# A change to a kernel

A Trainium2 kernel in raw Bass. Each change is traced through the code before it is run; then its result is given, and at the end why.

## The inputs

From the reference program:

~~~python
kernel_name = 'mk_early_fusion_d2_tok_img768_r4_0912c6'
~~~

The reference program's inputs, by name, type and shape:

~~~text
x: float32 [32, 3, 64, 64]
txt: float32 [32, 77, 192]
L0_tok_W: float32 [192, 768]
L0_tok_b: float32 [192]
L0_attn_qkv_weight: float32 [576, 192]
L0_attn_qkv_bias: float32 [576]
L0_attn_proj_weight: float32 [192, 192]
L0_attn_proj_bias: float32 [192]
L0_ffn_gate_w: float32 [8, 192]
L0_ffn_shared_gate: float32 [2, 768, 192]
L0_ffn_shared_up: float32 [2, 768, 192]
L0_ffn_shared_down: float32 [2, 192, 768]
L0_ffn_routed_gate: float32 [8, 768, 192]
L0_ffn_routed_up: float32 [8, 768, 192]
L0_ffn_routed_down: float32 [8, 192, 768]
L1_attn_W_in: float32 [192, 1548]
L1_attn_conv_w: float32 [4, 1548]
L1_attn_theta_raw: float32 [1, 1, 12, 64, 1]
L1_attn_w_int_raw: float32 [1, 1, 6, 2, 64, 1]
L1_attn_decay_slopes: float32 [12]
L1_attn_score_scale: float32 [12]
L1_attn_score_bias: float32 [12]
L1_attn_phase_scale: float32 [12]
L1_attn_gated_norm_weight: float32 [1536]
L1_attn_W_readout: float32 [12, 128, 384]
L1_attn_W_gate: float32 [192, 1536]
L1_attn_W_out: float32 [2304, 192]
L1_ffn_ln1_g: float32 [192]
L1_ffn_ln1_b: float32 [192]
L1_ffn_qkv_w: float32 [576, 192]
L1_ffn_proj_w: float32 [192, 192]
L1_ffn_proj_b: float32 [192]
L1_ffn_ln2_g: float32 [192]
L1_ffn_ln2_b: float32 [192]
L1_ffn_gate_w: float32 [8, 192]
L1_ffn_gate_b: float32 [8]
L1_ffn_w1: float32 [8, 768, 192]
L1_ffn_b1: float32 [8, 768]
L1_ffn_w2: float32 [8, 192, 768]
L1_ffn_b2: float32 [8, 192]
~~~

## The kernel

This version passes the check below. Parts that the changes do not touch are left out, as marked.

~~~python
from contextlib import ExitStack, contextmanager
import numpy as np
import concourse.bass as bass
from concourse import mybir
F32 = mybir.dt.float32
BF16 = mybir.dt.bfloat16
I32 = mybir.dt.int32
ALU = mybir.AluOpType
ACT = mybir.ActivationFunctionType
X = mybir.AxisListType.X
ds = bass.ds
B, NP_, NTXT, D = 32, 16, 77, 192
L = NP_ + NTXT
T = B * L
TP = 124
TPG = 3
SPG = 4
GT = TP * TPG
G = T // GT
NTILE = T // TP
D1 = D - 128
KP = 768
HEADS, HD = 12, 16
HID, NE = 768, 8
IC = HID // 128
assert GT == SPG * L and G * GT == T
class Core:
# ... lines 28 to 30 left out
        self.H = self.sb(ctx, "H", [TP, NTILE * D])
        self.x0 = self.sb(ctx, "x0", [128, T])
        self.x1 = self.sb(ctx, "x1", [D1, T])
        self.ident = self.sb(ctx, "ident", [128, 128])
        self.ones_row = self.sb(ctx, "ones_row", [1, 128])
        self.eps5 = self.sb(ctx, "eps5", [128, 1])
        self.eps6 = self.sb(ctx, "eps6", [128, 1])
        self.PS = ctx.enter_context(nc.psum_tensor("PS", [128, 8, 512], F32))
    def sb(self, ctx, name, shape, dt=F32):
        return ctx.enter_context(self.nc.sbuf_tensor(name, shape, dt))
    def sem(self, ctx, name):
        self.sems.append(self.nc.alloc_semaphore(name))
        return self.sems[-1]
    @contextmanager
    def phase(self):
        self.sems = []
        with ExitStack() as ctx:
            yield ctx
        for sem in self.sems:
            self.nc.gpsimd.sem_clear(sem)
        self.nc.extend_free_semaphores([sem.num for sem in self.cleared])
        self.cleared = self.sems
def embed(k, a):
# ... lines 54 to 56 left out
    with k.phase() as ctx:
# ... lines 58 to 67 left out
        with nc.Block() as block:
            @block.sync
            def _(sp):
# ... lines 71 to 75 left out
                for m in range(NPT):
                    sp.wait_ge(ev, m + 1)
                    sp.dma_start(a["h0"][8 * m:8 * m + 8, 0:NP_, :], eo[:, m, :]).then_inc(joined, 16)
                sp.wait_ge(joined, 16 * (NPT + 1))
                sp.dma_start(k.H[:, :].rearrange("p (t d) -> p t d", d=D),
                             a["h0"].rearrange("b l d -> (b l) d").rearrange("(t p) d -> p t d", p=TP)).then_inc(h_in, 16)
                sp.wait_ge(h_in, 16)
            @block.vector
            def _(v):
                v.memset(k.ones_row[:, :], 1.0).then_inc(consts, 1)
                v.memset(k.eps5[:, :], 1e-5).then_inc(consts, 1)
                v.memset(k.eps6[:, :], 1e-6).then_inc(consts, 1)
            @block.tensor
            def _(pe):
                pe.wait_ge(loaded, 64)
                pe.wait_ge(consts, 3)
                for m in range(NPT):
                    for c in range(KC):
                        pe.matmul(k.PS[:, m, 0:D], xp[:, c, m * 128:(m + 1) * 128], wp[:, c, :],
                                  start=(c == 0), stop=False)
                    pe.matmul(k.PS[:, m, 0:D], k.ones_row[:, :], bp[:, :], start=False, stop=True).then_inc(mm, 1)
            @block.scalar
            def _(act):
                for m in range(NPT):
                    act.wait_ge(mm, m + 1)
                    act.activation(eo[:, m, :], k.PS[:, m, 0:D], ACT.Copy).then_inc(ev, 1)
def layernorm(k, tag, src, keep=None, gain=None):
    nc = k.nc
    with k.phase() as ctx:
# ... lines 105 to 118 left out
        with nc.Block() as block:
            if gain:
                @block.sync
                def _(sp):
                    for n, ap in enumerate(gain):
                        sp.dma_start(gb[0:128, n:n + 1], ap[0:128, :]).then_inc(gb_in, 16)
                        sp.dma_start(gb[0:D1, n + 2:n + 3], ap[128:D, :]).then_inc(gb_in, 16)
            @block.vector
            def _(v):
                with v.Fori(0, NTILE) as t:
                    v.bn_stats(st[:, ds(t * 6, 6)], src[:, ds(t * D, D)]).then_inc(stats, 1)
                v.wait_ge(stats, NTILE)
# ... lines 131 to 133 left out
                v.reciprocal(rs[:, :], sd[:, :]).then_inc(rs_ready, 1)
# ... lines 135 to 149 left out
            def _(pe):
                if keep is not None:
                    return
                pe.sem_inc(turned, 2)
# ... lines 154 to 164 left out
            def _(act):
                act.wait_ge(aggr, NTILE)
                act.activation(sd[:, :], mv[:, :].rearrange("p (t s) -> p t s", s=2)[:, :, 1], ACT.Sqrt,
                               bias=k.eps5[0:TP, :]).then_inc(sd_ready, 1)
                if keep is not None:
                    return
                act.sem_inc(ps_free, 2)
                if gain:
                    act.wait_ge(gb_in, 64)
                with act.Fori(0, G // 2) as i:
                    for half in range(2):
                        g = i * 2 + half
                        act.wait_ge(turned, g + 3)
                        for c, (dst, n) in enumerate(((k.x0, 128), (k.x1, D1))):
                            if gain:
                                ins = act.activation(dst[:, ds(g * GT, GT)], k.PS[0:n, 2 * half + c, 0:GT], ACT.Identity,
                                                     scale=gb[0:n, 2 * c:2 * c + 1], bias=gb[0:n, 2 * c + 1:2 * c + 2])
# ... lines 182 to 184 left out
def attention(k, tag, resid, w, proj, proj_b, qk_b=None, v_b=None, smooth=False):
    nc = k.nc
    NC = HEADS // 4
    WQK = 2 * NC * 128
    WC = WQK + D
    VA = HD + 1
    with k.phase() as ctx:
        w0 = k.sb(ctx, tag + "w0", [128, WC])
        w1 = k.sb(ctx, tag + "w1", [D1, WC])
        p0 = k.sb(ctx, tag + "p0", [128, D])
        p1 = k.sb(ctx, tag + "p1", [D1, D])
        pb = k.sb(ctx, tag + "pb", [1, D])
        qkb = k.sb(ctx, tag + "qkb", [128, 2 * NC])
        vb = k.sb(ctx, tag + "vb", [1, D])
        xg0 = k.sb(ctx, tag + "xg0", [128, GT])
        xg1 = k.sb(ctx, tag + "xg1", [D1, GT])
        qT = k.sb(ctx, tag + "qT", [128, NC, GT])
        kbd = k.sb(ctx, tag + "kbd", [128, NC, SPG, 4, L])
        vo = k.sb(ctx, tag + "vo", [L, 2, HEADS, VA])
        P = k.sb(ctx, tag + "P", [L, 2, NC, 4, L])
        PT = k.sb(ctx, tag + "PT", [L, 2, NC, 4, L])
        mx = k.sb(ctx, tag + "mx", [L, 2, NC, 4])
        rz = k.sb(ctx, tag + "rz", [L, 2, HEADS])
        o = k.sb(ctx, tag + "o", [L, 2, HEADS, HD])
        oT0 = k.sb(ctx, tag + "oT0", [128, GT])
# ... lines 210 to 221 stand in the diff
                         (p1[:, :], proj[128:D, :]), (pb[:, :], proj_b)]
                if qk_b is not None:
                    loads += [(qkb[:, :], qk_b), (vb[:, :], v_b)]
                for dst, src in loads:
                    sp.dma_start(dst, src).then_inc(s["w_in"], 16)
            n_loads = 7 if qk_b is not None else 5
            def ready(e):
                e.wait_ge(s["w_in"], 16 * n_loads)
                e.wait_ge(s["prep"], 3)
                if smooth:
                    e.wait_ge(s["smoothed"], 4)
            @block.gpsimd
            def _(po):
                po.memset(kbd[:, :, :, :, :], 0.0).then_inc(s["prep"], 1)
                for half in range(2):
# ... lines 237 to 250 stand in the diff
                        v.tensor_reduce(sm[0:n, c:c + 1], xx[:, :], X, ALU.max, apply_absolute_value=True).then_inc(s["smooth_max"], 1)
                        v.tensor_reduce(sm[0:n, 2 + c:3 + c], ww[:, :], X, ALU.max, apply_absolute_value=True).then_inc(s["smooth_max"], 1)
                    v.wait_ge(s["smooth_ln"], 4)
                    for c, n in enumerate((128, D1)):
                        v.tensor_scalar(sm[0:n, 6 + c:7 + c], sm[0:n, 6 + c:7 + c], -0.65, None, ALU.mult).then_inc(s["smooth_sum"], 1)
                    v.wait_ge(s["smooth_sum"], 2)
                    for c, n in enumerate((128, D1)):
                        v.scalar_tensor_tensor(sm[0:n, 8 + c:9 + c], sm[0:n, 4 + c:5 + c], 0.35, sm[0:n, 6 + c:7 + c],
                                               ALU.mult, ALU.add).then_inc(s["smooth_sum"], 1)
                    v.wait_ge(s["smooth_exp"], 2)
                    for c, n in enumerate((128, D1)):
                        v.tensor_scalar(sm[0:n, 10 + c:11 + c], sm[0:n, 10 + c:11 + c], 4.0 / 3.0, None, ALU.mult).then_inc(s["smooth_cs"], 1)
                    v.wait_ge(s["smooth_cs"], 2)
                    for c, n in enumerate((128, D1)):
                        v.tensor_scalar(sm[0:n, 12 + c:13 + c].bitcast(I32), sm[0:n, 10 + c:11 + c].bitcast(I32),
                                        -8388608, None, ALU.bitwise_and).then_inc(s["smooth_cs"], 1)
                    v.wait_ge(s["smooth_cs"], 4)
                    for c, n in enumerate((128, D1)):
                        v.reciprocal(sm[0:n, 14 + c:15 + c], sm[0:n, 12 + c:13 + c]).then_inc(s["smooth_inv"], 1)
                    v.wait_ge(s["smooth_inv"], 2)
                    for c, (xx, ww, n) in enumerate(((k.x0, w0, 128), (k.x1, w1, D1))):
# ... lines 272 to 278 stand in the diff
                            r = slice(32 * j, 32 * j + 32)
                            dst = kbd[r, c, :, j, :]
                            src = k.PS[r, TB + c, 0:GT].rearrange("p (s l) -> p s l", s=SPG)
                            if qk_b is not None:
                                ins = v.tensor_scalar(dst, src, qkb[r, NC + c:NC + c + 1], None, ALU.add)
# ... lines 284 to 322 stand in the diff
                    act.wait_ge(s["smooth_max"], 4)
                    for c, n in enumerate((128, D1)):
                        for q in (0, 2):
                            act.activation(sm[0:n, 4 + q + c:5 + q + c], sm[0:n, q + c:q + c + 1], ACT.Ln).then_inc(s["smooth_ln"], 1)
                    act.wait_ge(s["smooth_sum"], 4)
# ... lines 328 to 334 stand in the diff
                            ins = act.activation(qT[:, c, :], k.PS[:, SB + c, 0:GT], ACT.Identity, bias=qkb[:, c:c + 1])
                        else:
                            ins = act.activation(qT[:, c, :], k.PS[:, SB + c, 0:GT], ACT.Copy)
                        ins.then_inc(s["q_ev"], 1)
                    for c in range(NC):
                        act.wait_ge(s["qk_mm"], g * 2 * NC + NC + c + 1)
                        for j in (0, 1):
                            r = slice(32 * j, 32 * j + 32)
                            dst = kbd[r, c, :, j, :]
                            src = k.PS[r, TB + c, 0:GT].rearrange("p (s l) -> p s l", s=SPG)
                            if qk_b is not None:
                                ins = act.activation(dst, src, ACT.Identity, bias=qkb[r, NC + c:NC + c + 1])
# ... lines 347 to 439 stand in the diff
    with k.phase() as ctx:
        g0 = k.sb(ctx, tag + "g0", [128, 128])
        g1 = k.sb(ctx, tag + "g1", [D1, 128])
        gbias = k.sb(ctx, tag + "gbias", [128, 1])
        b2s = k.sb(ctx, tag + "b2s", [NE, D])
        lt = k.sb(ctx, tag + "lt", [128, GT])
        big = lambda n: k.sb(ctx, tag + n, [TP, NTILE, NE])
        lg, pr, key, cand, oh1, oh2, rank = (big(n) for n in ("lg", "pr", "key", "cand", "oh1", "oh2", "rank"))
        r1 = k.sb(ctx, tag + "r1", [TP, 8, NTILE])
        cwg = k.sb(ctx, tag + "cwg", [TP, TPG, NE])
        cwT = k.sb(ctx, tag + "cwT", [NE, GT])
        w_in = k.sem(ctx, tag + "w_in")
        lt_mm = k.sem(ctx, tag + "lt_mm")
        lt_ready = k.sem(ctx, tag + "lt_ready")
# ... lines 454 to 463 left out
        n_loads = 2 + (gate_b is not None) + (b2 is not None)
        with nc.Block() as block:
            @block.sync
            def _(sp):
                sp.dma_start(g0[:, :], gate[0:128, :]).then_inc(w_in, 16)
                sp.dma_start(g1[:, :], gate[128:D, :]).then_inc(w_in, 16)
                if gate_b is not None:
                    sp.dma_start(gbias[:, :], gate_b).then_inc(w_in, 16)
                if b2 is not None:
                    sp.dma_start(b2s[:, :], b2).then_inc(w_in, 16)
            @block.tensor
            def _(pe):
# ... lines 476 to 499 left out
            def _(act):
                act.wait_ge(w_in, 16 * n_loads)
                with act.Fori(0, G) as g:
# ... lines 503 to 506 left out
                    else:
                        act.activation(lt[:, :], k.PS[:, 0, 0:GT], ACT.Copy).then_inc(lt_ready, 1)
                    act.wait_ge(l_turned, g + 2)
                    act.activation(lg[:, ds(g * TPG, TPG), :], k.PS[0:TP, 1, 0:TPG * 128].rearrange("p (t e) -> p t e", e=128)[:, :, 0:NE], ACT.Copy).then_inc(l_ready, 1)
                act.wait_ge(shifted, 1)
                act.activation(pr[:, :, :], pr[:, :, :], ACT.Exp).then_inc(exp_ready, 1)
                if b2 is None:
                    return
                with act.Fori(0, G) as g:
                    act.wait_ge(cw_turned, g + 2)
                    act.wait_ge(b_mm, g + 1)
                    act.activation(cwT[:, :], k.PS[0:NE, 2, 0:GT], ACT.Copy).then_inc(cwT_ready, 1)
            @block.vector
            def _(v):
                for sem in (lt_ready, l_ready, l_turned, cw_turned, cwT_ready, b_added, b_mm):
                    v.sem_inc(sem, 1)
# ... lines 523 to 525 left out
                def after(ins):
                    nonlocal done
                    done += 1
                    ins.then_inc(step, 1)
                    v.wait_ge(step, done)
# ... lines 531 to 538 left out
                v.tensor_tensor(pr[:, :, :], lg[:, :, :], over(r1[:, 0, :]), ALU.subtract).then_inc(shifted, 1)
# ... lines 540 to 563 left out
                with v.Fori(0, G) as g:
                    v.wait_ge(cw_turned, g + 1)
                    v.tensor_copy(cwg[:, :, :], cwv[:, ds(g * TPG, TPG), 0:NE]).then_inc(cwg_ready, 1)
# ... lines 567 to 571 left out
def experts(k, tag, cw, n_exp, up, down, gated, b1=None):
# ... lines 573 to 579 left out
    with k.phase() as ctx:
# ... lines 581 to 606 left out
        y_added = k.sem(ctx, tag + "y_added")
        N_LOADS = 4
        with nc.Block() as block:
            @block.sync
            def _(sp):
                if b1 is not None:
                    sp.dma_start(b1s[:, :], b1).then_inc(b1_in, 16)
                with sp.Fori(0, n_exp) as e:
                    sp.wait_ge(w_split, e + 1)
                    sp.dma_start(f0[:, :], up[ds(e, 1), 0:128, :].rearrange("a p n -> (a p) n")).then_inc(w_in, 16)
                    sp.dma_start(f1[0:D1, :], up[ds(e, 1), 128:D, :].rearrange("a p n -> (a p) n")).then_inc(w_in, 16)
                    sp.dma_start(f1[D1:2 * D1, :], up[ds(e, 1), 128:D, :].rearrange("a p n -> (a p) n")).then_inc(w_in, 16)
                    sp.dma_start(fd[:, :].rearrange("p (c n) -> p c n", n=D),
                                 down[ds(e, 1), :, :].rearrange("a (c p) n -> p (a c) n", p=128)).then_inc(w_in, 16)
            @block.gpsimd
            def _(po):
# ... lines 623 to 636 left out
            def _(pe):
                pe.sem_inc(down_mm, NB)
                def first(h, n, c, g):
# ... lines 640 to 662 left out
                def group(h, g, ng, before):
                    for c in range(IC):
                        first(h, ng * IC + c, c, g)
                        if c >= LAG:
                            second(h, ng * IC + (c - LAG), c - LAG, ng)
                        elif before is not None:
                            second(before, (ng - 1) * IC + (c + IC - LAG), c + IC - LAG, ng - 1)
# ... lines 670 to 690 left out
            def _(act):
# ... lines 692 to 714 left out
            def _(v):
# ... lines 716 to 731 left out
                def add(e, g, ng):
                    v.wait_ge(down_mm, ng * IC + IC + NB)
                    for j in range(TPG):
                        t = g * TPG + j
                        r = k.H[:, ds(t * D, D)]
                        v.scalar_tensor_tensor(r, k.PS[0:TP, 4 + j, 0:D], cw[:, ds(t * n_exp + e, 1)], r,
                                               ALU.mult, ALU.add).then_inc(y_added, 1)
                def group(ng, before):
                    for c in range(IC):
                        if gated:
                            chunk(ng * IC + c, c)
                        if c == LAG - 1 and before is not None:
                            add(*before)
                        low(ng * IC + c, c)
# ... lines 746 to 763 left out
def memory_mixer(k, tag, a):
    nc = k.nc
    NWO = 3 * NKC
    with k.phase() as ctx:
# ... lines 768 to 802 left out
        BC, SS, RO, OB = 2, 3, 4, 6
        out_tile = lambda j: k.PS[0:TP, OB + j // 2, (j % 2) * D:(j % 2 + 1) * D]
        def after(e, sem, value):
            if not isinstance(value, int) or value > 0:
                e.wait_ge(s[sem], value)
        with nc.Block() as block:
            @block.sync
            def _(sp):
                for dst, src in ((wi0[:, :], a["mm_wi"][0:128, :]), (wi1[:, :], a["mm_wi"][128:D, :]),
                                 (cwt[:, :, :], a["mm_cw"]),
                                 (par[:, 0:3, :], a["mm_par"]), (hp[:, 0:3], a["mm_hp"]),
                                 (sel[:, :, :], a["c_sel"]), (tw[:, :], a["c_dist"]), (mask[:, :], a["c_mask"]),
                                 (mean[:, :], a["c_mean"]),
                                 (wg0[:, :], a["mm_wg"][0:128, :]), (wg1[:, :], a["mm_wg"][128:D, :])):
                    sp.dma_start(dst, src).then_inc(s["w_in"], 16)
                for dst, src in ((nw[:, :], a["mm_nw"]), (wr[:, :, :], a["mm_wr"]), (wo[:, :, :], a["mm_wo"])):
                    sp.dma_start(dst, src).then_inc(s["w_late"], 16)
            @block.tensor
            def _(pe):
# ... lines 822 to 839 left out
                def gate(g, c, i):
# ... lines 841 to 846 left out
                    hd = heads_of(c)[i]
# ... lines 848 to 856 left out
                def readout(g, c, i, q):
# ... lines 858 to 865 left out
                    hd = heads_of(c)[i]
# ... lines 867 to 940 left out
            def _(act):
# ... lines 942 to 1101 left out
            def _(v):
# ... lines 1103 to 1149 left out
                def phase(g, c):
                    i = g * NKC + c
                    v.wait_ge(s["abs_ready"], i + 1)
                    v.wait_ge(s["r_ready"], i + 1)
                    v.scalar_tensor_tensor(ab[:, :], ab[:, :], 1.0, r[:, c, :], ALU.add, ALU.mult).then_inc(s["newton"], 1)
                    v.wait_ge(s["newton"], i * 2 + 1)
                    v.scalar_tensor_tensor(ab[:, :], ab[:, :], 2.0, r[:, c, :], ALU.subtract, ALU.mult).then_inc(s["newton"], 1)
                    v.wait_ge(s["newton"], i * 2 + 2)
                    v.scalar_tensor_tensor(cs[:, c % 2, 1, :], z[:, 1 + c, :], par[:, 3, c:c + 1], ab[:, :], ALU.mult, ALU.mult).then_inc(s["phi_ready"], 1)
# ... lines 1159 to 1176 left out
                def values(g, c, i):
# ... lines 1178 to 1180 left out
                    v.scalar_tensor_tensor(y0[:, i, :], t0[:, i, :], 1.0, k.PS[:, RO + (3 * i) % 2, 0:GT], ALU.add, ALU.mult).then_inc(s["y_ready"], 1)
                def rest(g, c, i):
# ... lines 1183 to 1186 left out
                    v.scalar_tensor_tensor(y1[vr, c % 2, :], t1[vr, :], 1.0, k.PS[vr, RO + (3 * i + 2) % 2, 0:GT], ALU.add, ALU.mult).then_inc(s["y_ready"], 1)
                def add(g):
                    v.wait_ge(s["wo_mm"], (g + 1) * NWO + WO0)
                    for j in range(TPG):
                        h = k.H[:, ds((g * TPG + j) * D, D)]
                        ins = v.tensor_tensor(h, out_tile(j), h, ALU.add)
                    ins.then_inc(s["o_added"], 1)
                def norm(g):
                    v.wait_ge(s["rs_a"], g * 2 + 2)
                    v.scalar_tensor_tensor(rn[:, :], k.PS[:, SS, 0:GT], 1e-6, rq[:, :], ALU.add, ALU.mult).then_inc(s["rs_v"], 1)
                    v.wait_ge(s["rs_v"], g * 2 + 1)
                    v.tensor_tensor(rn[:, :], rn[:, :], rq[:, :], ALU.mult).then_inc(s["rs_v"], 1)
                    v.wait_ge(s["rs_v"], g * 2 + 2)
                    after(v, "hn_ready", g * KH)
                    v.scalar_tensor_tensor(rs[:, :], rn[:, :], 3.0, rq[:, :], ALU.subtract, ALU.mult).then_inc(s["rs_ready"], 1)
# ... lines 1202 to 1251 left out
            def _(po):
                po.wait_ge(s["w_late"], 16 * N_LATE)
                for hd in range(KH):
                    po.tensor_scalar(wr[:, hd, :], wr[:, hd, :], nw[:, hd:hd + 1], -0.5, ALU.mult, ALU.mult).then_inc(s["wr_scaled"], 1)
                po.tensor_scalar(wo[:, :, :], wo[:, :, :], 0.5, None, ALU.mult).then_inc(s["wo_scaled"], 1)
                def rotate(g, c):
# ... lines 1258 to 1260 left out
                    po.wait_ge(s["kvw_ready"], i + 1)
                    po.wait_ge(s["trig_ready"], i + 1)
                    po.tensor_tensor(ri[:, p, :, :], cs[:, p, :, :], kvw[:, p, :].unsqueeze(1).to_broadcast([128, 2, GT]), ALU.mult).then_inc(s["rot_ready"], 1)
                def products(g, c):
                    p = c % 2
                    i = g * NKC + c
                    po.wait_ge(s["run_ready"], i + 1)
                    after(po, "f_ready", i - 1)
                    if c % 2 == 0:
                        po.wait_ge(s["q_ready"], g * (2 * NQC) + (c + 2))
# ... lines 1271 to 1274 left out
                def gated(g, c):
                    po.wait_ge(s["f_ready"], g * NKC + c + 1)
                    po.wait_ge(s["g_ready"], g * KH + 2 * c + 2)
                    for i, hd in enumerate(heads_of(c)):
                        ins = po.tensor_tensor(f[:, hd, :], f[:, hd, :], sg[:, c % 2, i, :], ALU.mult)
                    ins.then_inc(s["h_ready"], 1)
                def normalise(g, c):
                    po.wait_ge(s["rs_ready"], g + 1)
                    for hd in heads_of(c):
                        po.tensor_tensor(f[:, hd, :], f[:, hd, :], rs[:, :], ALU.mult).then_inc(s["hn_ready"], 1)
                def round_of(B, C):
                    for t in range(NKC + 2):
                        if C is not None and t == 0:
                            normalise(C, 0)
                        if B is not None and t < NKC:
                            rotate(B, t)
                        if C is not None and t + 1 < NKC:
                            normalise(C, t + 1)
                        if B is not None and 1 <= t <= NKC:
                            products(B, t - 1)
                        if B is not None and t >= 2:
                            gated(B, t - 2)
                round_of(0, None)
                with po.Fori(1, G - 1) as g:
                    round_of(g, g - 1)
                round_of(G - 1, G - 2)
                round_of(None, G - 1)
START = 0
STOP = 9
def program(nc, a, out):
    with ExitStack() as ctx:
        k = Core(nc, ctx)
        embed(k, a)
        if START: debug_start(k, a)
        if START < 1:
            layernorm(k, "ln1_", k.H)
            attention(k, "at1_", k.H, a["at1_w"], a["at1_proj"], a["at1_proj_b"], a["at1_qk_b"], a["at1_v_b"], smooth=True)
        if START < 2 and STOP >= 2:
            with ExitStack() as part:
                layernorm(k, "ln2_", k.H)
                cw = k.sb(part, "cw1", [TP, NTILE * (NE + 2)])
                router(k, "rt1_", cw, a["rt1_gate"], True, n_cols=NE + 2)
                experts(k, "ex1_", cw, NE + 2, a["ex1_up"], a["ex1_down"], True)
        if START < 3 and STOP >= 3:
            layernorm(k, "ln3_", k.H)
            memory_mixer(k, "mm_", a)
        if START < 4 and STOP >= 4:
            with ExitStack() as part:
                k.Zr = k.sb(part, "Zr", [TP, NTILE * D])
                layernorm(k, "ln4_", k.H, keep=k.Zr)
                layernorm(k, "ln5_", k.Zr, gain=(a["ln1_g"], a["ln1_b"]))
                attention(k, "at2_", k.Zr, a["at2_w"], a["at2_proj"], a["at2_proj_b"])
                layernorm(k, "ln6_", k.Zr, gain=(a["ln2_g"], a["ln2_b"]))
                add_branch(k)
                cw = k.sb(part, "cw2", [TP, NTILE * NE])
                router(k, "rt2_", cw, a["rt2_gate"], False, gate_b=a["rt2_gate_b"], b2=a["ex2_b2"])
                experts(k, "ex2_", cw, NE, a["ex2_up"], a["ex2_down"], False, b1=a["ex2_b1"])
        store(k, out)
def debug_start(k, a):
    nc = k.nc
    with k.phase() as ctx:
        q = k.sem(ctx, "dbg")
        with nc.Block() as block:
            @block.sync
            def _(sp):
                sp.dma_start(k.H[:, :].rearrange("p (t d) -> p t d", d=D), a["start"].rearrange("b l d -> (b l) d").rearrange("(t p) d -> p t d", p=TP)).then_inc(q, 16)
                sp.wait_ge(q, 16)
def add_branch(k):
    with k.nc.Block() as block:
        @block.vector
        def _(v):
            v.tensor_tensor(k.H[:, :], k.H[:, :], k.Zr[:, :], ALU.add)
def store(k, out):
    nc = k.nc
    with k.phase() as ctx:
        stored = k.sem(ctx, "stored")
        with nc.Block() as block:
            @block.sync
            def _(sp):
                sp.dma_start(out.rearrange("b l d -> (b l) d").rearrange("(t p) d -> p t d", p=TP),
                             k.H[:, :].rearrange("p (t d) -> p t d", d=D)).then_inc(stored, 16)
                sp.wait_ge(stored, 16)
def layout(x):
    def col(v, n=1):
        return v.reshape(-1, n)
    def heads32(w):
        p = np.zeros((HEADS, 32) + w.shape[1:], w.dtype)
        p[:, 0:HD] = w.reshape((HEADS, HD) + w.shape[1:])
        return p.reshape((HEADS * 32,) + w.shape[1:])
# ... lines 1364 to 1388 left out
    def chunks(w):
        sc = np.zeros(w.shape[:-1] + (1, 128), w.dtype)
# ... lines 1391 to 1442 left out
~~~

## The check

Each version is built for the chip and then run in the instruction-level simulator with its race detector on. The run must end, and the outputs must be finite and agree with the reference within bounds. A version can fail by a data race, a semaphore race, a deadlock, NaN or inf, wrong values, a read of memory that it has not written, or a refusal by the build. The simulator fills memory that was never written with NaN and refuses most reads of bytes that still belong to an earlier tile.

## Change 1, to the kernel above

~~~diff
--- before.py
+++ after.py
@@ -210,12 +210,21 @@
         oT1 = k.sb(ctx, tag + "oT1", [D1, GT])
         sm = k.sb(ctx, tag + "sm", [128, 16])
         names = ("w_in", "smooth_max", "smooth_ln", "smooth_sum", "smooth_exp", "smooth_cs", "smooth_inv", "smoothed",
-                 "prep", "xg_ready", "qk_mm", "q_ev", "k_ev_a", "k_ev_v", "v_mm", "v_ev", "s_mm", "mx_ready",
+                 "prep", "xg_begun", "xg_ready", "qk_mm", "q_ev", "k_ev_a", "k_ev_v", "v_mm", "v_ev", "s_mm", "mx_ready",
                  "s_free", "p_ready", "p_turned", "pt_ready", "o_mm", "rz_ready", "o_ready", "o_turned", "ot_ready",
                  "y_mm", "y_added")
         s = {n: k.sem(ctx, tag + n) for n in names}
         with nc.Block() as block:
             SB, TB, VB, OB = 0, NC, 2 * NC, 2 * NC + 1
+            OT = 4 * L
+            def after(e, sem, value):
+                if not isinstance(value, int) or value > 0:
+                    e.wait_ge(s[sem], value)
+            def all_groups(e, group):
+                group(0, True, False)
+                with e.Fori(1, G - 1) as g:
+                    group(g, False, False)
+                group(G - 1, False, True)
             @block.sync
             def _(sp):
                 loads = [(w0[:, :], w[0:128, :]), (w1[:, :], w[128:D, :]), (p0[:, :], proj[0:128, :]),
@@ -237,14 +246,15 @@
                     po.memset(vo[:, half, :, HD:VA], 1.0).then_inc(s["prep"], 1)
                 if smooth:
                     po.wait_ge(s["smoothed"], 4)
-                with po.Fori(0, G) as g:
-                    po.wait_ge(s["v_mm"], g * SPG + 1)
+                def group(g, first, last):
+                    if not first:
+                        po.wait_ge(s["v_mm"], g * SPG)
+                        po.sem_inc(s["xg_begun"], 1)
                     po.tensor_copy(xg0[:, :], k.x0[:, ds(g * GT, GT)]).then_inc(s["xg_ready"], 1)
                     po.tensor_copy(xg1[:, :], k.x1[:, ds(g * GT, GT)]).then_inc(s["xg_ready"], 1)
+                all_groups(po, group)
             @block.vector
             def _(v):
-                for n in ("v_mm", "o_mm", "y_added", "v_ev", "s_free", "pt_ready", "ot_ready"):
-                    v.sem_inc(s[n], 1)
                 if smooth:
                     v.wait_ge(s["w_in"], 16 * n_loads)
                     for c, (xx, ww, n) in enumerate(((k.x0, w0, 128), (k.x1, w1, D1))):
@@ -272,7 +282,7 @@
                         v.tensor_scalar(ww[:, :], ww[:, :], sm[0:n, 12 + c:13 + c], None, ALU.mult).then_inc(s["smoothed"], 1)
                         v.tensor_scalar(xx[:, :], xx[:, :], sm[0:n, 14 + c:15 + c], None, ALU.mult).then_inc(s["smoothed"], 1)
                 ready(v)
-                with v.Fori(0, G) as g:
+                def k_blocks(g):
                     for c in range(NC):
                         v.wait_ge(s["qk_mm"], g * 2 * NC + NC + c + 1)
                         for j in (2, 3):
@@ -284,39 +294,55 @@
                             else:
                                 ins = v.tensor_copy(dst, src)
                         ins.then_inc(s["k_ev_v"], 1)
-                    def softmax_shift(n):
-                        u = g * SPG + n
-                        h = n % 2
-                        v.wait_ge(s["v_mm"], u + 2)
-                        v.wait_ge(s["o_mm"], u + 1)
-                        v.tensor_copy(vo[:, h, :, 0:HD], k.PS[0:L, VB, 0:D].rearrange("p (h d) -> p h d", d=HD)).then_inc(s["v_ev"], 1)
-                        v.wait_ge(s["s_mm"], u + 1)
-                        sc = k.PS[0:L, SB:SB + NC, 0:4 * L].rearrange("p c (j l) -> p c j l", j=4)
-                        v.tensor_reduce(mx[:, h, :, :], sc, X, ALU.max).then_inc(s["mx_ready"], 1)
-                        v.wait_ge(s["mx_ready"], u + 1)
-                        for c in range(NC):
-                            ins = v.tensor_tensor(P[:, h, c, :, :], sc[:, c, :, :],
-                                                  mx[:, h, c, :].unsqueeze(2).to_broadcast([L, 4, L]), ALU.subtract)
-                        ins.then_inc(s["s_free"], 1)
-                    def normalise(n):
-                        u = g * SPG + n
-                        h = n % 2
-                        v.wait_ge(s["o_mm"], u + 2)
-                        oo = k.PS[0:L, OB, 0:HEADS * VA].rearrange("p (h d) -> p h d", d=VA)
-                        v.reciprocal(rz[:, h, :], oo[:, :, HD]).then_inc(s["rz_ready"], 1)
-                        v.wait_ge(s["rz_ready"], u + 1)
-                        v.tensor_tensor(o[:, h, :, :], oo[:, :, 0:HD], rz[:, h, :].unsqueeze(2).to_broadcast([L, HEADS, HD]),
-                                        ALU.mult).then_inc(s["o_ready"], 1)
-                    for n in range(SPG + 1):
-                        if n < SPG:
-                            softmax_shift(n)
-                        if n > 0:
-                            normalise(n - 1)
+                def softmax_shift(u, h):
+                    v.wait_ge(s["s_mm"], u + 1)
+                    sc = k.PS[0:L, SB:SB + NC, 0:4 * L].rearrange("p c (j l) -> p c j l", j=4)
+                    v.tensor_reduce(mx[:, h, :, :], sc, X, ALU.max).then_inc(s["mx_ready"], 1)
+                    v.wait_ge(s["mx_ready"], u + 1)
+                    after(v, "p_turned", u - 1)
+                    for c in range(NC):
+                        ins = v.tensor_tensor(P[:, h, c, :, :], sc[:, c, :, :],
+                                              mx[:, h, c, :].unsqueeze(2).to_broadcast([L, 4, L]), ALU.subtract)
+                    ins.then_inc(s["s_free"], 1)
+                    v.wait_ge(s["v_mm"], u + 1)
+                    after(v, "o_mm", u - 1)
+                    v.tensor_copy(vo[:, h, :, 0:HD], k.PS[0:L, VB, 0:D].rearrange("p (h d) -> p h d", d=HD)).then_inc(s["v_ev"], 1)
+                def normalise(u, h):
+                    v.wait_ge(s["o_mm"], u + 1)
+                    oo = k.PS[0:L, OB, 0:HEADS * VA].rearrange("p (h d) -> p h d", d=VA)
+                    v.reciprocal(rz[:, h, :], oo[:, :, HD]).then_inc(s["rz_ready"], 1)
+                    v.wait_ge(s["rz_ready"], u + 1)
+                    after(v, "o_turned", u - 1)
+                    v.tensor_tensor(o[:, h, :, :], oo[:, :, 0:HD], rz[:, h, :].unsqueeze(2).to_broadcast([L, HEADS, HD]),
+                                    ALU.mult).then_inc(s["o_ready"], 1)
+                def add(g):
                     v.wait_ge(s["y_mm"], g + 1)
                     for j in range(TPG):
                         r = resid[:, ds((g * TPG + j) * D, D)]
-                        ins = v.tensor_tensor(r, k.PS[0:TP, SB + j, 0:D], r, ALU.add)
+                        ins = v.tensor_tensor(r, k.PS[0:TP, TB + j, 0:D], r, ALU.add)
                     ins.then_inc(s["y_added"], 1)
+                def group(g, first, last):
+                    u = g * SPG
+                    if first:
+                        k_blocks(0)
+                        softmax_shift(0, 0)
+                    softmax_shift(u + 1, 1)
+                    if not first:
+                        normalise(u - 1, 1)
+                    softmax_shift(u + 2, 0)
+                    normalise(u, 0)
+                    softmax_shift(u + 3, 1)
+                    if not first:
+                        add(g - 1)
+                    normalise(u + 1, 1)
+                    if not last:
+                        k_blocks(g + 1)
+                    normalise(u + 2, 0)
+                    if not last:
+                        softmax_shift(u + 4, 0)
+                all_groups(v, group)
+                normalise(G * SPG - 1, 1)
+                add(G - 1)
             @block.scalar
             def _(act):
                 if smooth:
@@ -328,7 +354,7 @@
                     for c, n in enumerate((128, D1)):
                         act.activation(sm[0:n, 10 + c:11 + c], sm[0:n, 8 + c:9 + c], ACT.Exp).then_inc(s["smooth_exp"], 1)
                 ready(act)
-                with act.Fori(0, G) as g:
+                def q_and_k(g):
                     for c in range(NC):
                         act.wait_ge(s["qk_mm"], g * 2 * NC + c + 1)
                         if qk_b is not None:
@@ -347,93 +373,125 @@
                             else:
                                 ins = act.activation(dst, src, ACT.Copy)
                         ins.then_inc(s["k_ev_a"], 1)
-                    def exps(n):
-                        u = g * SPG + n
-                        h = n % 2
-                        act.wait_ge(s["s_free"], u + 2)
-                        act.activation(P[:, h, :, :, :], P[:, h, :, :, :], ACT.Exp, scale=float(HD) ** -0.5).then_inc(s["p_ready"], 1)
-                        act.wait_ge(s["p_turned"], u + 1)
-                        for c in range(NC):
-                            ins = act.activation(PT[:, h, c, :, :], k.PS[0:L, TB + c, 0:4 * L].rearrange("p (j l) -> p j l", j=4), ACT.Copy)
-                        ins.then_inc(s["pt_ready"], 1)
-                    def turn_out(n):
-                        u = g * SPG + n
-                        act.wait_ge(s["o_turned"], u + 1)
-                        act.activation(oT0[:, n * L:(n + 1) * L], k.PS[:, OB, 210:210 + L], ACT.Copy).then_inc(s["ot_ready"], 1)
-                        act.activation(oT1[:, n * L:(n + 1) * L], k.PS[0:D1, OB, 310:310 + L], ACT.Copy).then_inc(s["ot_ready"], 1)
-                    for n in range(SPG + 1):
-                        if n < SPG:
-                            exps(n)
-                        if n > 0:
-                            turn_out(n - 1)
+                def exps(u, h):
+                    act.wait_ge(s["s_free"], u + 1)
+                    act.activation(P[:, h, :, :, :], P[:, h, :, :, :], ACT.Exp, scale=float(HD) ** -0.5).then_inc(s["p_ready"], 1)
+                def turned_p(u, h):
+                    act.wait_ge(s["p_turned"], u + 1)
+                    after(act, "o_mm", u - 1)
+                    for c in range(NC):
+                        ins = act.activation(PT[:, h, c, :, :], k.PS[0:L, TB + c, 0:4 * L].rearrange("p (j l) -> p j l", j=4), ACT.Copy)
+                    ins.then_inc(s["pt_ready"], 1)
+                def turned_out(u, n):
+                    act.wait_ge(s["o_turned"], u + 1)
+                    act.activation(oT0[:, n * L:(n + 1) * L], k.PS[:, TB, OT:OT + L], ACT.Copy).then_inc(s["ot_ready"], 1)
+                    act.activation(oT1[:, n * L:(n + 1) * L], k.PS[0:D1, TB + 1, OT:OT + L], ACT.Copy).then_inc(s["ot_ready"], 1)
+                def group(g, first, last):
+                    u = g * SPG
+                    if first:
+                        q_and_k(0)
+                        exps(0, 0)
+                    for n in range(SPG):
+                        if n + 1 == SPG and not last:
+                            q_and_k(g + 1)
+                        if n + 1 < SPG or not last:
+                            exps(u + n + 1, (n + 1) % 2)
+                        turned_p(u + n, n % 2)
+                        if n >= 2:
+                            turned_out(u + n - 2, n - 2)
+                        elif not first:
+                            turned_out(u + n - 2, n + 2)
+                all_groups(act, group)
+                for n in (2, 3):
+                    turned_out((G - 1) * SPG + n, n)
             @block.tensor
             def _(pe):
                 ready(pe)
-                with pe.Fori(0, G) as g:
-                    pe.wait_ge(s["y_added"], g + 1)
+                def q_and_k(g):
                     for half, base in ((0, SB), (1, TB)):
                         for c in range(NC):
                             wc = slice((half * NC + c) * 128, (half * NC + c + 1) * 128)
                             pe.matmul(k.PS[:, base + c, 0:GT], w0[:, wc], k.x0[:, ds(g * GT, GT)], start=True, stop=False)
                             pe.matmul(k.PS[:, base + c, 0:GT], w1[:, wc], k.x1[:, ds(g * GT, GT)], start=False, stop=True).then_inc(s["qk_mm"], 1)
-                    pe.wait_ge(s["xg_ready"], g * 2 + 2)
-                    def v_and_scores(n):
-                        u = g * SPG + n
-                        pe.wait_ge(s["v_ev"], u + 1)
-                        t = slice(n * L, (n + 1) * L)
-                        pe.matmul(k.PS[0:L, VB, 0:D], xg0[:, t], w0[:, WQK:WC], start=True, stop=False)
-                        ins = pe.matmul(k.PS[0:L, VB, 0:D], xg1[:, t], w1[:, WQK:WC], start=False, stop=v_b is None)
-                        if v_b is not None:
-                            ins = pe.matmul(k.PS[0:L, VB, 0:D], k.ones_row[:, 0:L], vb[:, :], start=False, stop=True)
-                        ins.then_inc(s["v_mm"], 1)
-                        if n == 0:
-                            pe.wait_ge(s["q_ev"], g * NC + NC)
-                            pe.wait_ge(s["k_ev_a"], g * NC + NC)
-                            pe.wait_ge(s["k_ev_v"], g * NC + NC)
-                        pe.wait_ge(s["s_free"], u + 1)
-                        for c in range(NC):
-                            ins = pe.matmul(k.PS[0:L, SB + c, 0:4 * L], qT[:, c, t], kbd[:, c, n, :, :], start=True, stop=True)
-                        ins.then_inc(s["s_mm"], 1)
-                    def turn_p(n):
-                        u = g * SPG + n
-                        h = n % 2
-                        pe.wait_ge(s["p_ready"], u + 1)
-                        pe.wait_ge(s["pt_ready"], u + 1)
-                        for c in range(NC):
-                            for j in range(4):
-                                ins = pe.transpose(k.PS[0:L, TB + c, j * L:(j + 1) * L], P[:, h, c, j, :], k.ident[0:L, 0:L])
-                        ins.then_inc(s["p_turned"], 1)
-                    def weigh(n):
-                        u = g * SPG + n
-                        h = n % 2
-                        pe.wait_ge(s["v_ev"], u + 2)
-                        pe.wait_ge(s["pt_ready"], u + 2)
-                        pe.wait_ge(s["ot_ready"], 2 * u + 1)
-                        for hd in range(HEADS):
-                            ins = pe.matmul(k.PS[0:L, OB, hd * VA:(hd + 1) * VA], PT[:, h, hd // 4, hd % 4, :], vo[:, h, hd, :],
-                                            start=True, stop=True)
-                        ins.then_inc(s["o_mm"], 1)
-                    def turn_o(n):
-                        u = g * SPG + n
-                        h = n % 2
-                        pe.wait_ge(s["o_ready"], u + 1)
-                        oc = o[:, h, :, :].rearrange("p h d -> p (h d)")
-                        pe.transpose(k.PS[:, OB, 210:210 + L], oc[:, 0:128], k.ident[0:L, 0:L])
-                        pe.transpose(k.PS[0:D1, OB, 310:310 + L], oc[:, 128:D], k.ident[0:L, 0:L]).then_inc(s["o_turned"], 1)
-                    v_and_scores(0)
-                    for n in range(SPG):
-                        turn_p(n)
-                        if n + 1 < SPG:
-                            v_and_scores(n + 1)
-                        weigh(n)
-                        turn_o(n)
-                    pe.wait_ge(s["ot_ready"], g * 2 * SPG + 2 * SPG + 1)
+                def scores_and_v(g, n):
+                    u = g * SPG + n
+                    t = slice(n * L, (n + 1) * L)
+                    if n == 0:
+                        pe.wait_ge(s["q_ev"], g * NC + NC)
+                        pe.wait_ge(s["k_ev_a"], g * NC + NC)
+                        pe.wait_ge(s["k_ev_v"], g * NC + NC)
+                        pe.wait_ge(s["xg_ready"], g * 2 + 2)
+                    after(pe, "s_free", u)
+                    for c in range(NC):
+                        ins = pe.matmul(k.PS[0:L, SB + c, 0:4 * L], qT[:, c, t], kbd[:, c, n, :, :], start=True, stop=True)
+                    ins.then_inc(s["s_mm"], 1)
+                    after(pe, "v_ev", u)
+                    pe.matmul(k.PS[0:L, VB, 0:D], xg0[:, t], w0[:, WQK:WC], start=True, stop=False)
+                    ins = pe.matmul(k.PS[0:L, VB, 0:D], xg1[:, t], w1[:, WQK:WC], start=False, stop=v_b is None)
+                    if v_b is not None:
+                        ins = pe.matmul(k.PS[0:L, VB, 0:D], k.ones_row[:, 0:L], vb[:, :], start=False, stop=True)
+                    ins.then_inc(s["v_mm"], 1)
+                def turn_p(u, h):
+                    pe.wait_ge(s["p_ready"], u + 1)
+                    after(pe, "pt_ready", u)
+                    after(pe, "ot_ready", 2 * (u - 2))
+                    for c in range(NC):
+                        for j in range(4):
+                            ins = pe.transpose(k.PS[0:L, TB + c, j * L:(j + 1) * L], P[:, h, c, j, :], k.ident[0:L, 0:L])
+                    ins.then_inc(s["p_turned"], 1)
+                def weigh(u, h):
+                    pe.wait_ge(s["v_ev"], u + 1)
+                    pe.wait_ge(s["pt_ready"], u + 1)
+                    after(pe, "o_ready", u)
+                    for hd in range(HEADS):
+                        ins = pe.matmul(k.PS[0:L, OB, hd * VA:(hd + 1) * VA], PT[:, h, hd // 4, hd % 4, :], vo[:, h, hd, :],
+                                        start=True, stop=True)
+                    ins.then_inc(s["o_mm"], 1)
+                def turn_o(u, h):
+                    pe.wait_ge(s["o_ready"], u + 1)
+                    oc = o[:, h, :, :].rearrange("p h d -> p (h d)")
+                    pe.transpose(k.PS[:, TB, OT:OT + L], oc[:, 0:128], k.ident[0:L, 0:L])
+                    pe.transpose(k.PS[0:D1, TB + 1, OT:OT + L], oc[:, 128:D], k.ident[0:L, 0:L]).then_inc(s["o_turned"], 1)
+                def project(g):
+                    pe.wait_ge(s["ot_ready"], g * 2 * SPG + 2 * SPG)
                     for j in range(TPG):
                         t = slice(j * TP, (j + 1) * TP)
-                        pe.matmul(k.PS[0:TP, SB + j, 0:D], oT0[:, t], p0[:, :], start=True, stop=False)
-                        pe.matmul(k.PS[0:TP, SB + j, 0:D], oT1[:, t], p1[:, :], start=False, stop=False)
-                        ins = pe.matmul(k.PS[0:TP, SB + j, 0:D], k.ones_row[:, 0:TP], pb[:, :], start=False, stop=True)
+                        pe.matmul(k.PS[0:TP, TB + j, 0:D], oT0[:, t], p0[:, :], start=True, stop=False)
+                        pe.matmul(k.PS[0:TP, TB + j, 0:D], oT1[:, t], p1[:, :], start=False, stop=False)
+                        ins = pe.matmul(k.PS[0:TP, TB + j, 0:D], k.ones_row[:, 0:TP], pb[:, :], start=False, stop=True)
                     ins.then_inc(s["y_mm"], 1)
+                def group(g, first, last):
+                    u = g * SPG
+                    if first:
+                        q_and_k(0)
+                        scores_and_v(0, 0)
+                    for n in range(SPG):
+                        if n + 1 < SPG:
+                            scores_and_v(g, n + 1)
+                        elif not last:
+                            pe.wait_ge(s["s_free"], u + SPG)
+                            pe.wait_ge(s["pt_ready"], u + SPG - 1)
+                            pe.wait_ge(s["ot_ready"], 2 * (u + 1))
+                            q_and_k(g + 1)
+                        if n >= 1 or not first:
+                            weigh(u + n - 1, (n - 1) % 2)
+                        if n + 1 == SPG and not last:
+                            scores_and_v(g + 1, 0)
+                        if n == 2 and not first:
+                            project(g - 1)
+                            pe.wait_ge(s["y_added"], g)
+                        turn_p(u + n, n % 2)
+                        if n >= 2 or not first:
+                            turn_o(u + n - 2, n % 2)
+                all_groups(pe, group)
+                u = G * SPG
+                weigh(u - 1, 1)
+                pe.wait_ge(s["pt_ready"], u)
+                pe.wait_ge(s["ot_ready"], 2 * (u - 2))
+                turn_o(u - 2, 0)
+                pe.wait_ge(s["ot_ready"], 2 * (u - 1))
+                turn_o(u - 1, 1)
+                project(G - 1)
 def router(k, tag, cw, gate, on_softmax, gate_b=None, b2=None, n_cols=NE):
     nc = k.nc
     NTE = NTILE * NE
~~~

### Trace

1. The diff, hunk by hunk.
- Names: adds `xg_begun`; adds `OT = 4 * L` = 372, the helper `after`, and `all_groups` (group 0, `Fori(1, G - 1)`, group G-1; G = 8).
- Pool: xg0/xg1 copies now wait `v_mm >= g*SPG`.
- Vector: the seven `sem_inc` seeds go; `k_blocks`, `softmax_shift`, `normalise` and `add` are software-pipelined; `add` reads banks TB+j.
- Scalar: `q_and_k`, `exps`, `turned_p`, `turned_out` are pipelined; `turned_out` reads TB and TB+1 at columns 372:465.
- Tensor: scores come before V; `turn_o` moves from OB columns 210/310 to TB/TB+1 at 372; `project` moves to TB+j. Banks: SB 0-2, TB 3-5, VB 6, OB 7.

2. Do the removed seeds leave counts off by one? Old waits such as `o_mm, u + 2` become `u + 1`, and free-slot waits such as `v_ev, u` start at 0 and are skipped for ints <= 0. In the Fori, g >= 1 gives u >= 4, so `u - 1` and `2 * (u - 2)` are positive. The counts match.

3. xg. Group 1 overwrites xg0 after `v_mm >= 4`, so V of units 0-3 is done. The tensor engine reads after `xg_ready >= g*2+2`, and the next increments need `v_mm >= 4(g+1)`. `xg_begun` has no printed waiter, so it satisfies no wait. This is closed.

4. SBUF double buffers. P[h] at unit u waits `p_turned >= u-1`, which is turn_p(u-2). PT[h] and vo[h] wait `o_mm >= u-1`, which is weigh(u-2). o[h] waits `o_turned >= u-1`, which is turn_o(u-2). All reuse distances are two, matching h = u % 2. qT and kbd for g+1 are rewritten after `qk_mm` of g+1, issued after the scores of u+3; the Trainium skill states that matmuls finish in program order, so those reads are over. oT0 slot 0 of group g follows `o_turned >= u+1`, and turn_o(u) follows project(g-1) and `y_added >= g`. These are ordered.

5. Can the pipelines deadlock? First group on the tensor engine: qk(0), S0, S1, turn_p0, S2, weigh0, turn_p1, S3, weigh1, turn_p2, turn_o0, qk(1), weigh2, S4, turn_p3, turn_o1. Vector: K(0), sm0, sm1, sm2, norm0, sm3, norm1, K(1), norm2, sm4.
sm2 waits `o_mm >= 1` (weigh0, after S2). weigh0 needs v_ev 1 and pt_ready 1, both available. sm3 waits `o_mm >= 2`; weigh1 needs o_ready 1 from norm0, which precedes sm3. qk(1) needs s_free 4, incremented before sm3's own o_mm wait, plus pt_ready 3 and ot_ready 2. weigh2 needs o_ready 2 from norm1. sm4 needs S4, which needs K(1). The order is acyclic.

6. Middle group, u = 4: S5, weigh3, turn_p4, turn_o2, S6, weigh4, turn_p5, turn_o3, S7, weigh5, project(0), `y_added >= 1`, turn_p6, turn_o4, qk(2), weigh6, S8, turn_p7, turn_o5. project needs ot_ready 8; scalar gives turned_out(3) at n = 1. add(0) follows sm7, whose S7 and weigh5 precede project. Scalar's exps(8) needs S8 and sm8, while turned_p(7) comes later but S8 does not need it. At the tail, weigh31 needs o_ready 31 from norm30, inside the last group; turn_o30 and turn_o31 then have ot_ready 60 and 62. No cycle appears.

7. Bytes and banks at SB, VB and OB. Scores wait `s_free >= u`, V waits `v_ev >= u`, and weigh waits `o_ready >= u`; every reader is finished. Columns 372:465 fit 512, and Scalar may read PSUM at these addresses.

8. TB, qk and project. qk(g+1) waits pt_ready u+3 and ot_ready 2(u+1), covering the last turned_p(u+2) and turned_out(u). project at n = 2 follows weigh(u+1), which waited pt_ready u+2, and waits ot_ready 8g. The K drain is shared by Scalar (partitions 0-63) and Vector (64-127), different quadrants. These are separated.

9. TB, turn_p against turned_out. turn_p(u) waits `ot_ready >= 2(u-2)`, so turned_out(u-3) is complete before the bank is written. This is covered.

10. TB, turn_o against turned_p. Directly after turn_p(u), the tensor queue issues turn_o(u-2). Its only wait is `pe.wait_ge(s["o_ready"], u + 1)` with its own unit, so o_ready >= u-1. Scalar meanwhile runs `act.wait_ge(s["p_turned"], u + 1)` and reads `k.PS[0:L, TB + c, 0:4 * L]`. Is there any edge from pt_ready u+1 to turn_o(u-2)? The printed waits before it are p_ready u+1, pt_ready u and ot_ready 2(u-2); none covers turned_p(u). The wait on pt_ready u+1 comes only in weigh(u), after turn_o.

11. Numbers for u = 2: p_turned reaches 3 and Scalar reads banks 3-5, columns 0:372, partitions 0-92. turn_o(0) writes bank 3, partitions 0-127, and bank 4, partitions 0-63, columns 372:465, once o_ready >= 1. norm0 runs on Vector right after sm2, while Scalar is still at exps(2), so o_ready can already be met when turn_p(2) ends. The bytes are disjoint, but the bank and quadrants 0-2 are shared. The Trainium skill's PSUM page states that a tensor write and a Scalar read of one bank and quadrant collide even at disjoint columns, and that hardware does not arbitrate.

12. Does the o_ready chain hold it off indirectly? o_ready 1 comes from norm0, depending on weigh0 and pt_ready 1, not 3. The same gap recurs for u = 3, 4, up to 31. Only the final turn_o(30) follows `pt_ready >= 32`.

13. Weighing. Counts, buffer reuse and progress hold. The fault is the unordered shared bank between `turn_o` and `turned_p`, from unit 2 on. The forecast is a PSUM bank conflict reported as a data race; what could still save the version is a detector that compares bytes only.

Verdict before the run: it fails with a data race (chance of passing: 31 in 100).

### Result

The version failed with a data race.

~~~text
PsumBankConflict: PSUM bank conflict (core 0): Activation READ(PS) and the earlier PE WRITE(PS) both use PSUM bank 3, partitions 0-31, and nothing orders them: the earlier instruction is PE instruction #173 and engine Activation is only synchronized with PE instructions through #172.
Prior Instruction I-1096 :  PE Matmult wait:S[at1_o_ready]>=1 out=[dt.float32@PS_set+1908:[[4096, 128], [1, 93]]] in=[dt.float32@ident_set:[[128, 93], [1, 93]], dt.float32@at1_o_set:[[384, 93], [1, 128]]] start_tensor_calc=True stop_tensor_calc=True is_transpose=True tile_size=(128, 128) tile_position=(0, 0) 
Current Instruction I-805 : ACT Activation wait:S[at1_o_mm]>=1 out=[dt.float32@at1_PT_set:[[2232, 93], [1, 372]]] in=[dt.float32@PS_set+1536:[[4096, 93], [1, 372]], 0, 1, 0] func=ActivationFunctionType.Copy 
~~~

## Trying a fix

Steps 10 and 11 found this: PE #173 is `turn_o(0)`, waiting `o_ready` 1 and writing bank 3 from 1908 = 1536 + 372. The Activation read from 1536 with `o_mm` 1 is `turned_p(2)`. PE needs `pt_ready >= u + n + 1` before the loop's `turn_o`.

~~~diff
--- before.py
+++ after.py
@@ -483,4 +483,5 @@
                         turn_p(u + n, n % 2)
                         if n >= 2 or not first:
+                            pe.wait_ge(s["pt_ready"], u + n + 1)
                             turn_o(u + n - 2, n % 2)
                 all_groups(pe, group)
~~~

`turned_p(u + n)` increments `pt_ready` on its last bank copy, so the new wait puts all three reads before both transposes. The risk is a deadlock: that copy needs `turn_p(u + n)`, `weigh(u + n - 2)` and, through the preceding `exps`, the scores of the next unit. PE issues all of these earlier, including at group edges. The tail already waits `pt_ready` 32. A fault hidden in left-out lines or in the later projection remains possible. Chance of passing: 88 in 100.

The patched version passed the check.

The pass confirms that the added wait removes the reported conflict and brings no deadlock in the simulator; the patched version was not run on a chip. The patch cures the fault. It gives up the overlap of the loop's `turn_o(u + n - 2, n % 2)` with `turned_p` of unit `u + n`. Another place, which no run tested, is `turned_p`, with a wait there for `o_turned` to reach `u - 1`.

## Why change 1 failed

The rule is that PSUM accesses of two engines are kept apart by bank and 32-partition quadrant, not by bytes; it comes from the Trainium skill's PSUM page. Before the change `turn_o` wrote `OB`, bank 7, while P was drained from `TB`, so no edge was needed.

A chip would be harmed whenever the two overlap: the skill gives `PSUM_COLLISION`, status 1004 and wrong data read.

The trace in hindsight. Steps 10 and 11 decided it, down to the unit, the bank and the disjoint columns.

Step 10, "comes only in weigh(u)": false for units 2, 6 and so on up to 26. For unit 2, `pe.wait_ge(s["pt_ready"], u + SPG - 1)` asks for 3 before `q_and_k(g + 1)`, ahead of weigh(2). It still stands after `turn_o(0)`, so the finding holds.

Step 12, "Only the final turn_o(30) follows": false. `turn_o(u - 1, 1)`, unit 31, also comes after `pe.wait_ge(s["pt_ready"], u)`, which is 32.

The result settles step 13's doubt about a byte-only detector: this one goes by bank and partitions. The pass of the patched version, which adds a single wait on the tensor queue, supports steps 5 and 6 on progress.

To carry over. When PE output is moved into spare columns of a PSUM bank that another engine drains, check that each new PE write is ordered against that drain by bank and quadrant. A PE write to the reader's bank and quadrant, issued after the increment that releases the reader, must be ordered against the read by a wait on one of the two engines, unless an earlier wait already does so.
